# Moving the quantised-activation transpose from DMA to the tensor engine, with a new PSUM layout for the down projection

A Trainium2 kernel in raw Bass, reviewed for correctness before it was run.

## The reference

~~~python
import numpy as np
import jax
import jax.numpy as jnp
def _softmax(x, axis=-1):
    return jax.nn.softmax(x, axis=axis)
def _gelu(x):
    return jax.nn.gelu(x, approximate=True)
def _silu(x):
    return jax.nn.silu(x)
def _sigmoid(x):
    return jax.nn.sigmoid(x)
def _layernorm(x, axis=-1, eps=1e-05):
    m = jnp.mean(x, axis=axis, keepdims=True)
    v = jnp.var(x, axis=axis, keepdims=True)
    return (x - m) / jnp.sqrt(v + eps)
def _scatter_add(tgt, idx, src, axis=0):
    return tgt.at[idx].add(src)
def _segment_sum(src, seg, n):
    return jax.ops.segment_sum(src, seg, n)
kernel_name = 'mk_cond_seq_d1_seqx_r4_0b3fc7'
def setup_inputs(seed: int=0):
    np.random.seed(seed)
    _w = jnp.asarray
    def _rec_inputs():
        import jax
        import jax.numpy as jnp
        _rk = jax.random.key(seed)
        x = -0.0003929 + 0.9999 * jax.random.normal(jax.random.fold_in(_rk, 1), (128, 64, 256), jnp.float32)
        _lenS = 64 - jax.random.randint(jax.random.fold_in(_rk, 7), (128,), 0, max(1, 64 // 4) + 1, jnp.int32)
        _lenS2 = 64 - jax.random.randint(jax.random.fold_in(_rk, 8), (128,), 0, max(1, 64 // 4) + 1, jnp.int32)
        cond_256 = -0.0209273 + 1.04763 * jax.random.normal(jax.random.fold_in(_rk, 11), (128, 64), jnp.float32)
        return (x, cond_256)
    x, cond_256 = _rec_inputs()
    def _L0_cond_setup():
        import jax, jax.numpy as jnp
        import numpy as np
        EPS = 1e-06
        def act_quant(x):
            scale = 127.0 / jnp.clip(jnp.max(jnp.abs(x), axis=-1, keepdims=True), 1e-05, None)
            return jnp.clip(jnp.round(x * scale), -128.0, 127.0) / scale
        def weight_quant(w):
            scale = 1.0 / jnp.clip(jnp.mean(jnp.abs(w)), 1e-05, None)
            return jnp.clip(jnp.round(w * scale), -1.0, 1.0) / scale
        key = jax.random.key(seed)
        k0, k1, k2, k3, k4 = jax.random.split(key, 5)
        B, S, D, FF, C = (4, 1024, 256, 1024, 64)
        return {'x': jax.random.normal(k0, (B, S, D), jnp.float32), 'cond': jax.random.normal(k1, (B, C), jnp.float32), 'norm_w': jax.random.normal(k2, (D, C), jnp.float32) * 0.02, 'up_w': jax.random.normal(k3, (2 * FF, D), jnp.float32) * 0.02, 'down_w': jax.random.normal(k4, (D, FF), jnp.float32) * 0.02}
    _L0_cond_all = _L0_cond_setup()
    _L0_cond_in = {k: v for k, v in _L0_cond_all.items() if k in ('norm_w', 'up_w', 'down_w')}
    del _L0_cond_all
    return {'x': x, 'cond_256': cond_256, 'L0_cond_norm_w': _L0_cond_in['norm_w'], 'L0_cond_up_w': _L0_cond_in['up_w'], 'L0_cond_down_w': _L0_cond_in['down_w']}
def reference(x, cond_256, L0_cond_norm_w, L0_cond_up_w, L0_cond_down_w):
    import jax
    import jax.numpy as jnp
    def _L0_cond_ref(x, cond, norm_w, up_w, down_w):
        import jax, jax.numpy as jnp
        import numpy as np
        EPS = 1e-06
        def act_quant(x):
            scale = 127.0 / jnp.clip(jnp.max(jnp.abs(x), axis=-1, keepdims=True), 1e-05, None)
            return jnp.clip(jnp.round(x * scale), -128.0, 127.0) / scale
        def weight_quant(w):
            scale = 1.0 / jnp.clip(jnp.mean(jnp.abs(w)), 1e-05, None)
            return jnp.clip(jnp.round(w * scale), -1.0, 1.0) / scale
        scale = cond @ norm_w.T + 1.0
        ms = jnp.mean(x * x, axis=-1, keepdims=True)
        h = x * (scale[:, None, :] * jax.lax.rsqrt(ms + EPS))
        u = h @ up_w.T
        val, gate = jnp.split(u, 2, axis=-1)
        h = val * jax.nn.gelu(gate, approximate=False)
        hq = h + jax.lax.stop_gradient(act_quant(h) - h)
        wq = down_w + jax.lax.stop_gradient(weight_quant(down_w) - down_w)
        y = hq @ wq.T
        return y + x
    x = _L0_cond_ref(x, cond_256, L0_cond_norm_w, L0_cond_up_w, L0_cond_down_w)
    return x
_drawn_inputs = setup_inputs
def setup_inputs(seed=0):
    import zlib
    import numpy as np
    out = dict(_drawn_inputs(seed))
    spreads = {}
    factors = {'cond_256': 8.0, 'L0_cond_norm_w': 8.0}
    for name, (base, spread) in spreads.items():
        noise = np.random.default_rng([zlib.crc32(name.encode()), seed]).standard_normal(out[name].shape)
        drawn = base * np.exp(spread * noise) if base else spread * noise
        out[name] = jnp.asarray(drawn.astype(out[name].dtype))
    for name, factor in factors.items():
        out[name] = (out[name] * factor).astype(out[name].dtype)
    return out
~~~

## The kernel before

This version passed the check below.

~~~python
import concourse.bass as bass
from concourse import mybir
from contextlib import ExitStack
def cond_bitlinear_ffn(nc: bass.Bass, x, condT, norm_wT, up_wT, down_wT, out):
    fp32, fp16, bf16 = mybir.dt.float32, mybir.dt.float16, mybir.dt.bfloat16
    int16, int32 = mybir.dt.int16, mybir.dt.int32
    ALU, ACT, AX = mybir.AluOpType, mybir.ActivationFunctionType, mybir.AxisListType
    P = 128
    B, S, D = x.shape
    C = condT.shape[0]
    FF = down_wT.shape[0]
    KD = D // P
    NF = FF // P
    NG = 4
    TOK = NG * P
    NT = B * S // TOK
    G = NT * NG
    BT = TOK // S
    SP_B = P // BT
    CW = 512
    NJ = FF // CW
    VAL, GATE = 0, 1
    AHEAD = 2
    HS, QS, US = 3, 3, 3
    EPS = 1e-6
    QMIN = 1e-5
    TINY = 1e-30
    W_TOP, H_TOP = 2.0 ** 14, 2.0 ** 10
    EXP_BITS = 0x7F800000
    x_tiles = x.rearrange("b s d -> (b s) d").rearrange("(t p n) d -> t p (n d)", p=P, n=NG)
    out_tiles = out.rearrange("b s d -> (b s) d").rearrange("(t p n) d -> t p (n d)", p=P, n=NG)
    scale_dram = nc.dram_tensor("scale_dram", [B, D], fp32).ap()
    ctx = ExitStack()
    with ctx:
        def sb(name, shape, dt):
            return ctx.enter_context(nc.sbuf_tensor(name, shape, dt))
        def pb(name, shape, dt=fp32):
            return ctx.enter_context(nc.psum_tensor(name, shape, dt))
        def sem(name):
            return ctx.enter_context(nc.semaphore(name))
        ident = sb("ident", [P, P], fp32)
        ones = sb("ones", [P, P], fp32)
        half_neg = sb("half_neg", [P, NG], fp32)
        eps = sb("eps", [P, NG], fp32)
        table = sb("table", [P, 1], fp32)
        cond_sb = sb("cond_sb", [C, B], fp32)
        norm_sb = sb("norm_sb", [C, D], fp32)
        cond_rep = sb("cond_rep", [C, BT, SP_B], fp32)
        scale_nat = sb("scale_nat", [P, D], fp32)
        scale_tok = sb("scale_tok", [P, 2, D], fp32)
        smax = sb("smax", [P, 1], fp32)
        wmax = sb("wmax", [P, NJ, KD, 2], fp32)
        top = sb("top", [1, 1 + 2 * NJ], fp32)
        top_low = sb("top_low", [1, 1 + 2 * NJ], fp32)
        top_pow = sb("top_pow", [1, 1 + 2 * NJ], fp32)
        power = sb("power", [P, 1 + 2 * NJ], fp32)
        recip = sb("recip", [P, 1 + 2 * NJ], fp32)
        comp = sb("comp", [P, NJ, 2], fp32)
        w_in = sb("w_in", [P, NJ, KD, 2, CW], fp32)
        w_hi = sb("w_hi", [P, NJ, KD, 2, CW], fp16)
        w_lo = sb("w_lo", [P, NJ, KD, 2, CW], fp16)
        dw = sb("dw", [P, NF, D], fp32)
        dw_abs = sb("dw_abs", [P, NF, D], bf16)
        dw_int = sb("dw_int", [P, NF, D], int16)
        dw_q = sb("dw_q", [P, NF, D], bf16)
        dsum = sb("dsum", [P, 1], fp32)
        dmean = sb("dmean", [P, 1], fp32)
        drec = sb("drec", [P, 1], fp32)
        dmean127 = sb("dmean127", [P, 1], fp32)
        x_sb = sb("x_sb", [P, 4, NG, D], fp32)
        squares_out = sb("squares_out", [P, 2, NG, D], fp32)
        msq = sb("msq", [P, 2, NG], fp32)
        msq_eps = sb("msq_eps", [P, 2, NG], fp32)
        rms = sb("rms", [P, 2, NG], fp32)
        rms_s = sb("rms_s", [P, 2, NG], fp32)
        h = sb("h", [P, 2, D], fp32)
        h_hl = sb("h_hl", [P, 2, 2, D], fp16)
        hT = sb("hT", [P, HS, 2, KD, P], fp16)
        gel = sb("gel", [P, US, CW], fp32)
        act_h = sb("act_h", [P, 2, NJ, CW], fp32)
        tmax = sb("tmax", [P, 2], fp32)
        tclip = sb("tclip", [P, 2], fp32)
        trec = sb("trec", [P, 2], fp32)
        deq = sb("deq", [P, 8], fp32)
        q_int = sb("q_int", [P, 2, FF], int16)
        q_bf = sb("q_bf", [P, 2, FF], bf16)
        qT = sb("qT", [P, QS, NF, P], bf16)
        y_sc = sb("y_sc", [P, 2, D], fp32)
        y_out = sb("y_out", [P, 2, NG, D], fp32)
        ps_gate = [pb(f"ps_gate{i}", [P, CW]) for i in range(US)]
        ps_val = [pb(f"ps_val{i}", [P, CW]) for i in range(US)]
        ps_y = [pb(f"ps_y{i}", [P, CW]) for i in range(2)]
        ps_awake, ps_row, ps_col = ps_gate[0], ps_gate[2], ps_val[2]
        cond_loaded = sem("cond_loaded")
        w_loaded = [[sem(f"w_loaded{j}{k}") for k in range(KD)] for j in range(NJ)]
        dw_loaded = sem("dw_loaded")
        x_loaded = [sem(f"x_loaded{i}") for i in range(4)]
        scale_stored = sem("scale_stored")
        scale_loaded = [sem(f"scale_loaded{i}") for i in range(2)]
        hT_loaded = [sem(f"hT_loaded{i}") for i in range(HS)]
        qT_loaded = [sem(f"qT_loaded{i}") for i in range(QS)]
        y_stored = [sem(f"y_stored{i}") for i in range(2)]
        const_ready = sem("const_ready")
        rms_step = sem("rms_step")
        rms_ready = sem("rms_ready")
        lo_ready = sem("lo_ready")
        y_summed = sem("y_summed")
        setup_step = sem("setup_step")
        rep_ready = sem("rep_ready")
        scale_ready = sem("scale_ready")
        scale0_ready = sem("scale0_ready")
        wmax_ready = sem("wmax_ready")
        smax_ready = sem("smax_ready")
        top_ready = sem("top_ready")
        recip_ready = sem("recip_ready")
        comp_ready = sem("comp_ready")
        wlo_ready = sem("wlo_ready")
        drec_ready = sem("drec_ready")
        dw_ready = sem("dw_ready")
        rms_s_ready = sem("rms_s_ready")
        hmul_ready = sem("hmul_ready")
        h_ready = sem("h_ready")
        tmax_ready = sem("tmax_ready")
        tclip_ready = sem("tclip_ready")
        trec_ready = sem("trec_ready")
        deq_ready = sem("deq_ready")
        qint_ready = sem("qint_ready")
        q_ready = sem("q_ready")
        table_ready = sem("table_ready")
        msq_ready = sem("msq_ready")
        whi_ready = sem("whi_ready")
        hi_ready = sem("hi_ready")
        gelu_ready = sem("gelu_ready")
        dsum_ready = sem("dsum_ready")
        dwint_ready = sem("dwint_ready")
        y_scaled = sem("y_scaled")
        cond_ready = sem("cond_ready")
        row_ready = sem("row_ready")
        spread_ready = sem("spread_ready")
        dtotal_ready = sem("dtotal_ready")
        gate_ready = sem("gate_ready")
        val_ready = sem("val_ready")
        y_ready = sem("y_ready")
        block = ctx.enter_context(nc.Block())
        @block.sync
        def _(sp):
            def load_x(t):
                if t >= 4:
                    sp.wait_ge(y_summed, NG * (t - 3))
                sp.dma_start(x_sb[:, t % 4, :, :].rearrange("p n d -> p (n d)"), x_tiles[t, :, :])\
                    .then_inc(x_loaded[t % 4], 16)
            def load_scale(t):
                if t == 1:
                    sp.wait_ge(scale_stored, 16)
                if t >= 2:
                    sp.wait_ge(hmul_ready, NG * (t - 1))
                rows = scale_dram[BT * t:BT * (t + 1), :].unsqueeze(1).broadcast_to([BT, SP_B, D])
                sp.dma_start(scale_tok[:, t % 2, :], rows).then_inc(scale_loaded[t % 2], 16)
            def turn_h(g):
                sp.wait_ge(lo_ready, g + 1)
                if g >= HS:
                    sp.wait_ge(val_ready, NJ * (g - HS + 1))
                sp.dma_start_transpose(out=hT[:, g % HS, :, :, :].rearrange("p s k t -> p (s k) t"),
                                       in_=h_hl[:, g % 2, :, :].rearrange("p s d -> p (s d)"))\
                    .then_inc(hT_loaded[g % HS], 16)
            def turn_q(g):
                sp.wait_ge(q_ready, g + 1)
                if g >= QS:
                    sp.wait_ge(y_ready, g - QS + 1)
                sp.dma_start_transpose(out=qT[:, g % QS, :, :], in_=q_bf[:, g % 2, :])\
                    .then_inc(qT_loaded[g % QS], 16)
            def store(t):
                sp.wait_ge(y_summed, NG * (t + 1))
                sp.dma_start(out_tiles[t, :, :], y_out[:, t % 2, :, :].rearrange("p n d -> p (n d)"))\
                    .then_inc(y_stored[t % 2], 16)
            sp.dma_start(cond_sb[:, :], condT).then_inc(cond_loaded, 16)
            sp.dma_start(norm_sb[:, :], norm_wT).then_inc(cond_loaded, 16)
            for j in range(NJ):
                for k in range(KD):
                    sp.dma_start(w_in[:, j, k, :, :], up_wT[:, j, k, :, :]).then_inc(w_loaded[j][k], 16)
            sp.wait_ge(scale_ready, 1)
            sp.dma_start(scale_dram, scale_nat[:, :]).then_inc(scale_stored, 16)
            load_x(1)
            turn_h(0)
            turn_h(1)
            sp.dma_start(dw[:, :, :], down_wT.rearrange("(f p) d -> p f d", p=P)).then_inc(dw_loaded, 16)
            load_scale(1)
            load_x(2)
            load_x(3)
            for g in range(G):
                t, n = g // NG, g % NG
                if g + AHEAD < G:
                    turn_h(g + AHEAD)
                if g >= 1:
                    turn_q(g - 1)
                if n == 2 and t + 2 < NT:
                    load_scale(t + 2)
                if n == 3 and t >= 1:
                    store(t - 1)
                    if t + 3 < NT:
                        load_x(t + 3)
            turn_q(G - 1)
            for n in range(NG):
                sp.wait_ge(y_summed, NG * (NT - 1) + n + 1)
                sp.dma_start(out_tiles[NT - 1, :, n * D:(n + 1) * D], y_out[:, (NT - 1) % 2, n, :])\
                    .then_inc(y_stored[(NT - 1) % 2], 16)
            sp.wait_ge(y_stored[0], 16 * (NT // 2))
            sp.wait_ge(y_stored[1], 16 * (NT // 2 - 1 + NG))
        @block.gpsimd
        def _(pool):
            def rms_of(t):
                pool.wait_ge(msq_ready, t + 1)
                nc.gpsimd.tensor_tensor(msq_eps[:, t % 2, :], msq[:, t % 2, :], eps[:, :], ALU.add)\
                    .then_inc(rms_step, 1)
                pool.wait_ge(rms_step, t + 1)
                if t >= 2:
                    pool.wait_ge(rms_s_ready, t - 1)
                nc.gpsimd.tensor_tensor(rms[:, t % 2, :], msq_eps[:, t % 2, :], half_neg[:, :], ALU.pow)\
                    .then_inc(rms_ready, 1)
            def low_part(g):
                pool.wait_ge(hi_ready, g + 1)
                nc.gpsimd.tensor_tensor(h_hl[:, g % 2, 1, :], h[:, g % 2, :], h_hl[:, g % 2, 0, :], ALU.subtract)\
                    .then_inc(lo_ready, 1)
            def sum_y(g):
                t, n = g // NG, g % NG
                if n == 0 and t >= 2:
                    pool.wait_ge(y_stored[t % 2], 16 * (t // 2))
                pool.wait_ge(y_scaled, g + 1)
                nc.gpsimd.tensor_tensor(y_out[:, t % 2, n, :], y_sc[:, g % 2, :], x_sb[:, t % 4, n, :], ALU.add)\
                    .then_inc(y_summed, 1)
            nc.gpsimd.memset(half_neg[:, :], -0.5).then_inc(const_ready, 1)
            nc.gpsimd.memset(eps[:, :], EPS).then_inc(const_ready, 1)
            nc.gpsimd.memset(ident[:, :], 0.0).then_inc(const_ready, 1)
            nc.gpsimd.memset(ones[:, :], 1.0).then_inc(const_ready, 1)
            pool.wait_ge(const_ready, 4)
            nc.gpsimd.affine_select(out=ident[:, :], in_=ident[:, :], compare_op=ALU.not_equal, fill=1.0,
                                    base=0, pattern=[[-1, P]], channel_multiplier=1).then_inc(const_ready, 1)
            rms_of(0)
            low_part(0)
            low_part(1)
            for g in range(G + 3):
                if g + AHEAD < G:
                    low_part(g + AHEAD)
                if g >= 3:
                    sum_y(g - 3)
                if g % NG == 1 and g // NG + 1 < NT:
                    rms_of(g // NG + 1)
        @block.scalar
        def _(act):
            def square(t, n):
                if n == 0:
                    act.wait_ge(x_loaded[t % 4], 16 * (t // 4 + 1))
                    if t >= 2:
                        act.wait_ge(rms_ready, t - 1)
                return nc.scalar.activation(squares_out[:, t % 2, n, :], x_sb[:, t % 4, n, :], ACT.Square, scale=D ** -0.5,
                                            accum_out=msq[:, t % 2, n:n + 1])
            def high_part(g):
                act.wait_ge(hmul_ready, g + 1)
                if g >= 2:
                    act.wait_ge(hT_loaded[(g - 2) % HS], 16 * ((g - 2) // HS + 1))
                nc.scalar.copy(h_hl[:, g % 2, 0, :], h[:, g % 2, :]).then_inc(hi_ready, 1)
            def w_high(j):
                act.wait_ge(recip_ready, 2 + j)
                for s in (GATE, VAL):
                    col = 1 + 2 * j + s
                    nc.scalar.activation(w_hi[:, j, :, s, :], w_in[:, j, :, s, :], ACT.Copy,
                                         scale=recip[:, col:col + 1]).then_inc(whi_ready, 1)
            def gelu(u):
                j = u % NJ
                if u < NJ:
                    act.wait_ge(comp_ready, j + 1)
                if u >= US:
                    act.wait_ge(h_ready, u - US + 1)
                act.wait_ge(gate_ready, u + 1)
                nc.scalar.activation(gel[:, u % US, :], ps_gate[u % US][:, :], ACT.Gelu,
                                     scale=comp[:, j, GATE:GATE + 1]).then_inc(gelu_ready, 1)
            def scale_y(g):
                if g >= 2:
                    act.wait_ge(y_summed, g - 1)
                act.wait_ge(deq_ready, g + 1)
                act.wait_ge(y_ready, g + 1)
                nc.scalar.activation(y_sc[:, g % 2, :], ps_y[g % 2][:, 0:D], ACT.Copy,
                                     scale=deq[:, g % 8:g % 8 + 1]).then_inc(y_scaled, 1)
            nc.scalar.dma_start(x_sb[:, 0, :, :].rearrange("p n d -> p (n d)"), x_tiles[0, :, :])\
                .then_inc(x_loaded[0], 16)
            act.wait_ge(const_ready, 1)
            nc.scalar.activation(table[:, :], half_neg[:, 0:1], ACT.Gelu).then_inc(table_ready, 1)
            for n in range(NG):
                ins = square(0, n)
            ins.then_inc(msq_ready, 1)
            high_part(0)
            high_part(1)
            w_high(0)
            w_high(1)
            for g in range(G + 3):
                if 1 <= g <= G:
                    gelu(NJ * g - 1)
                if g + AHEAD < G:
                    high_part(g + AHEAD)
                if g >= 3:
                    scale_y(g - 3)
                if g == 1:
                    act.wait_ge(dw_loaded, 16)
                    nc.scalar.activation(dw_abs[:, :, :], dw[:, :, :], ACT.Abs, accum_out=dsum[:, :])\
                        .then_inc(dsum_ready, 1)
                if g == 2:
                    act.wait_ge(drec_ready, 1)
                    nc.scalar.activation(dw_int[:, :, :], dw[:, :, :], ACT.Copy, scale=drec[:, 0:1])\
                        .then_inc(dwint_ready, 1)
                t, n = g // NG + 1, g % NG
                if t < NT and n < 2:
                    square(t, 2 * n)
                    ins = square(t, 2 * n + 1)
                    if n == 1:
                        ins.then_inc(msq_ready, 1)
                if g < G:
                    gelu(NJ * g)
        @block.vector
        def _(dve):
            count = [0]
            def chain(ins):
                count[0] += 1
                ins.then_inc(setup_step, 1)
                dve.wait_ge(setup_step, count[0])
            def power_of_two(lo, hi, above):
                chain(nc.vector.tensor_scalar(top_low[:, lo:hi], top[:, lo:hi], TINY, 1.0 / above, ALU.max, ALU.mult))
                nc.vector.tensor_scalar(top_pow[:, lo:hi].bitcast(int32), top_low[:, lo:hi].bitcast(int32), EXP_BITS,
                                        None, ALU.bitwise_and).then_inc(top_ready, 1)
            def take_power(lo, hi, i):
                dve.wait_ge(spread_ready, i + 1)
                chain(nc.vector.tensor_copy(power[:, lo:hi], ps_col[:, lo:hi]))
                nc.vector.reciprocal(recip[:, lo:hi], power[:, lo:hi]).then_inc(recip_ready, 1)
            def scales():
                dve.wait_ge(cond_ready, 1)
                nc.vector.tensor_scalar(scale_nat[:, :], ps_y[0][:, 0:D], 1.0, None, ALU.add).then_inc(scale_ready, 1)
                dve.wait_ge(scale_ready, 1)
                nc.vector.tensor_reduce(smax[:, :], scale_nat[:, :], AX.X, ALU.max, apply_absolute_value=True)\
                    .then_inc(smax_ready, 1)
                nc.vector.tensor_scalar(scale_tok[:, 0, :], ps_y[1][:, 0:D], 1.0, None, ALU.add)\
                    .then_inc(scale0_ready, 1)
            def weight_max(j, k):
                dve.wait_ge(w_loaded[j][k], 16)
                nc.vector.tensor_reduce(wmax[:, j, k, :], w_in[:, j, k, :, :], AX.X, ALU.max,
                                        apply_absolute_value=True).then_inc(wmax_ready, 1)
            def weight_power(j):
                lo, hi = 1 + 2 * j, 3 + 2 * j
                dve.wait_ge(row_ready, 2 + j)
                chain(nc.vector.tensor_reduce(top[:, lo:hi],
                                              ps_row[0:1, :].rearrange("o (k s p) -> o s k p", k=KD, s=2),
                                              AX.XY, ALU.max))
                power_of_two(lo, hi, W_TOP)
                take_power(lo, hi, 1 + j)
            def weight_low(j):
                lo = 1 + 2 * j
                for i, s in enumerate((GATE, VAL)):
                    dve.wait_ge(whi_ready, 2 * j + i + 1)
                    nc.vector.scalar_tensor_tensor(w_lo[:, j, :, s, :], w_in[:, j, :, s, :],
                                                   recip[:, lo + s:lo + s + 1], w_hi[:, j, :, s, :],
                                                   ALU.mult, ALU.subtract).then_inc(wlo_ready, 1)
                dve.wait_ge(recip_ready, 2 + j)
                nc.vector.tensor_scalar(comp[:, j, :], power[:, lo:lo + 2], power[:, 0:1], None, ALU.mult)\
                    .then_inc(comp_ready, 1)
            def scale_rms(t):
                dve.wait_ge(rms_ready, t + 1)
                nc.vector.tensor_scalar(rms_s[:, t % 2, :], rms[:, t % 2, :], recip[:, 0:1], None, ALU.mult)\
                    .then_inc(rms_s_ready, 1)
            def scale_h(g):
                t, n = g // NG, g % NG
                if n == 0:
                    dve.wait_ge(rms_s_ready, t + 1)
                    dve.wait_ge(x_loaded[t % 4], 16 * (t // 4 + 1))
                    if t == 0:
                        dve.wait_ge(scale0_ready, 1)
                    else:
                        dve.wait_ge(scale_loaded[t % 2], 16 * ((t + 1) // 2 if t % 2 else t // 2))
                if g >= 2:
                    dve.wait_ge(lo_ready, g - 1)
                nc.vector.scalar_tensor_tensor(h[:, g % 2, :], x_sb[:, t % 4, n, :], rms_s[:, t % 2, n:n + 1],
                                               scale_tok[:, t % 2, :], ALU.mult, ALU.mult).then_inc(hmul_ready, 1)
            def combine(u):
                g, j = u // NJ, u % NJ
                if u < NJ:
                    dve.wait_ge(comp_ready, j + 1)
                dve.wait_ge(gelu_ready, u + 1)
                dve.wait_ge(val_ready, u + 1)
                nc.vector.scalar_tensor_tensor(act_h[:, g % 2, j, :], ps_val[u % US][:, :], comp[:, j, VAL:VAL + 1],
                                               gel[:, u % US, :], ALU.mult, ALU.mult).then_inc(h_ready, 1)
            def token_scale(g):
                i = g % 2
                dve.wait_ge(h_ready, NJ * (g + 1))
                nc.vector.tensor_reduce(tmax[:, i:i + 1], act_h[:, i, :, :], AX.XY, ALU.max,
                                        apply_absolute_value=True).then_inc(tmax_ready, 1)
                dve.wait_ge(tmax_ready, g + 1)
                nc.vector.tensor_scalar(tclip[:, i:i + 1], tmax[:, i:i + 1], QMIN, None, ALU.max)\
                    .then_inc(tclip_ready, 1)
                dve.wait_ge(tclip_ready, g + 1)
                nc.vector.reciprocal(trec[:, i:i + 1], tclip[:, i:i + 1]).then_inc(trec_ready, 1)
            def dequant_scale(g):
                if g >= 8:
                    dve.wait_ge(y_scaled, g - 7)
                nc.vector.tensor_scalar(deq[:, g % 8:g % 8 + 1], tclip[:, g % 2:g % 2 + 1], dmean127[:, 0:1], None,
                                        ALU.mult).then_inc(deq_ready, 1)
            def quantise(g):
                i = g % 2
                dve.wait_ge(trec_ready, g + 1)
                nc.vector.tensor_scalar(q_int[:, i, :], act_h[:, i, :, :].rearrange("p j c -> p (j c)"),
                                        trec[:, i:i + 1], 127.0, ALU.mult, ALU.mult).then_inc(qint_ready, 1)
                if g >= 2:
                    dve.wait_ge(qT_loaded[(g - 2) % QS], 16 * ((g - 2) // QS + 1))
                dve.wait_ge(qint_ready, g + 1)
                nc.vector.tensor_copy(q_bf[:, i, :], q_int[:, i, :]).then_inc(q_ready, 1)
            def down_weight_mean():
                dve.wait_ge(dtotal_ready, 1)
                chain(nc.vector.tensor_scalar(dmean[:, :], ps_y[1][:, 0:1], 1.0 / (D * FF), QMIN, ALU.mult, ALU.max))
                nc.vector.reciprocal(drec[:, :], dmean[:, :]).then_inc(drec_ready, 1)
                chain(nc.vector.tensor_scalar(dmean127[:, :], dmean[:, :], 1.0 / 127.0, None, ALU.mult))
            def ternary_down_weights():
                dve.wait_ge(dwint_ready, 1)
                nc.vector.tensor_scalar(dw_q[:, :, :], dw_int[:, :, :], 1.0, -1.0, ALU.min, ALU.max)\
                    .then_inc(dw_ready, 1)
            dve.wait_ge(cond_loaded, 32)
            nc.vector.tensor_copy(cond_rep[:, :, :], cond_sb[:, 0:BT].unsqueeze(2).broadcast_to([C, BT, SP_B]))\
                .then_inc(rep_ready, 1)
            scales()
            dve.wait_ge(row_ready, 1)
            chain(nc.vector.tensor_reduce(top[:, 0:1], ps_row[0:1, 0:P], AX.X, ALU.max))
            power_of_two(0, 1, H_TOP)
            take_power(0, 1, 0)
            weight_max(0, 0)
            dve.wait_ge(recip_ready, 1)
            scale_rms(0)
            scale_h(0)
            scale_h(1)
            weight_max(0, 1)
            weight_power(0)
            weight_max(1, 0)
            weight_low(0)
            weight_max(1, 1)
            weight_power(1)
            weight_low(1)
            for g in range(G + 1):
                if g + AHEAD < G:
                    if (g + AHEAD) % NG == 0:
                        scale_rms((g + AHEAD) // NG)
                    scale_h(g + AHEAD)
                if g >= 1:
                    combine(NJ * g - 1)
                    token_scale(g - 1)
                    if g == 2:
                        down_weight_mean()
                        dequant_scale(0)
                    if g >= 2:
                        dequant_scale(g - 1)
                    quantise(g - 1)
                if g < G:
                    combine(NJ * g)
                if g == 2:
                    ternary_down_weights()
        @block.tensor
        def _(pe):
            def keep_awake(n):
                for _ in range(n):
                    nc.tensor.transpose(ps_awake[:, 0:P], ident[:, :], ident[:, :])
            def rows_of(columns):
                for i, col in enumerate(columns):
                    ins = nc.tensor.transpose(ps_row[0:1, i * P:(i + 1) * P], col, ident[:, :])
                ins.then_inc(row_ready, 1)
            def spread(lo, hi, i):
                pe.wait_ge(top_ready, i + 1)
                nc.tensor.matmul(ps_col[:, lo:hi], ones[0:1, :], top_pow[:, lo:hi], start=True, stop=True)\
                    .then_inc(spread_ready, 1)
            def weight_rows(j):
                pe.wait_ge(wmax_ready, KD * (j + 1))
                rows_of([wmax[:, j, k, s:s + 1] for k in range(KD) for s in (VAL, GATE)])
                spread(1 + 2 * j, 3 + 2 * j, 1 + j)
            def project(bank, g, j, s):
                hs = hT[:, g % HS, :, :, :]
                for k in range(KD):
                    nc.tensor.matmul(bank[:, :], hs[:, 0, k, :], w_hi[:, j, k, s, :], start=(k == 0), stop=False)
                    if g == 0 and k == 0:
                        pe.wait_ge(wlo_ready, 2 * j + (1 if s == GATE else 2))
                    nc.tensor.matmul(bank[:, :], hs[:, 0, k, :], w_lo[:, j, k, s, :], start=False, stop=False)
                for k in range(KD):
                    ins = nc.tensor.matmul(bank[:, :], hs[:, 1, k, :], w_hi[:, j, k, s, :], start=False,
                                           stop=(k == KD - 1))
                return ins
            def unit(u):
                g, j = u // NJ, u % NJ
                if u >= US:
                    pe.wait_ge(gelu_ready, u - US + 1)
                if g == 0:
                    pe.wait_ge(whi_ready, 2 * j + 1)
                if j == 0:
                    pe.wait_ge(hT_loaded[g % HS], 16 * (g // HS + 1))
                project(ps_gate[u % US], g, j, GATE).then_inc(gate_ready, 1)
                if u >= US:
                    pe.wait_ge(h_ready, u - US + 1)
                if g == 0:
                    pe.wait_ge(whi_ready, 2 * j + 2)
                project(ps_val[u % US], g, j, VAL).then_inc(val_ready, 1)
            def down(g):
                if g == 0:
                    pe.wait_ge(dw_ready, 1)
                if g >= 2:
                    pe.wait_ge(y_scaled, g - 1)
                pe.wait_ge(qT_loaded[g % QS], 16 * (g // QS + 1))
                for f in range(NF):
                    ins = nc.tensor.matmul(ps_y[g % 2][:, 0:D], qT[:, g % QS, f, :], dw_q[:, f, :], start=(f == 0),
                                           stop=(f == NF - 1))
                ins.then_inc(y_ready, 1)
            pe.wait_ge(const_ready, 5)
            keep_awake(10)
            pe.wait_ge(cond_loaded, 32)
            nc.tensor.matmul(ps_y[0][:, 0:D], cond_sb[:, :], norm_sb[:, :], start=True, stop=True)
            pe.wait_ge(rep_ready, 1)
            nc.tensor.matmul(ps_y[1][:, 0:D], cond_rep[:, :, :].rearrange("c b s -> c (b s)"), norm_sb[:, :],
                             start=True, stop=True).then_inc(cond_ready, 1)
            keep_awake(4)
            pe.wait_ge(smax_ready, 1)
            rows_of([smax[:, :]])
            spread(0, 1, 0)
            keep_awake(16)
            weight_rows(0)
            keep_awake(16)
            weight_rows(1)
            for g in range(G + 2):
                if g < G:
                    for j in range(NJ):
                        unit(NJ * g + j)
                if g == 1:
                    pe.wait_ge(dsum_ready, 1)
                    nc.tensor.matmul(ps_y[1][:, 0:1], ones[:, :], dsum[:, :], start=True, stop=True)\
                        .then_inc(dtotal_ready, 1)
                if g >= 2:
                    down(g - 2)
def chunks_first(up_w):
    ff, k = 512, 128
    w = up_w.reshape(2, up_w.shape[0] // (2 * ff), ff, up_w.shape[1] // k, k)
    return w.transpose(4, 1, 3, 0, 2).copy()
def kernel(x, cond_256, L0_cond_norm_w, L0_cond_up_w, L0_cond_down_w):
    import numpy as _np
    import concourse.bacc as _bacc
    from concourse import mybir as _mybir
    from concourse.bass_utils import run_bass_kernel_spmd as _run
    nc = _bacc.Bacc("TRN2", target_bir_lowering=False, num_devices=1)
    laid_out = {
        "x": _np.ascontiguousarray(x),
        "condT": _np.ascontiguousarray(_np.asarray(cond_256).T),
        "norm_wT": _np.ascontiguousarray(_np.asarray(L0_cond_norm_w).T),
        "up_wT": chunks_first(_np.ascontiguousarray(L0_cond_up_w)),
        "down_wT": _np.ascontiguousarray(_np.asarray(L0_cond_down_w).T),
    }
    args = [nc.dram_tensor(name, a.shape, _mybir.dt.from_np(a.dtype), kind="ExternalInput").ap()
            for name, a in laid_out.items()]
    out = nc.dram_tensor("out", laid_out["x"].shape, _mybir.dt.float32, kind="ExternalOutput").ap()
    cond_bitlinear_ffn(nc, *args, out)
    r = _run(nc, [laid_out], core_ids=[0])
    return r.results[0]["out"]
~~~

## The change

The change replaces the DMA transpose of the quantised activations with eight bf16 transposes on the tensor engine per token group. They land in a one-bank PSUM tensor `ps_q`, and the scalar engine copies that into `qT`. To free the bank, the two 256-column down-projection accumulators become the two halves of a single 2 KiB PSUM tensor. The aim is to take the DMA round trip and the sync queue off the path between quantisation and the down projection.

~~~diff
--- before.py
+++ after.py
@@ -38,8 +38,9 @@
             return ctx.enter_context(nc.psum_tensor(name, shape, dt))
         def sem(name):
             return ctx.enter_context(nc.semaphore(name))
         ident = sb("ident", [P, P], fp32)
+        ident_bf = sb("ident_bf", [P, P], bf16)
         ones = sb("ones", [P, P], fp32)
         half_neg = sb("half_neg", [P, NG], fp32)
         eps = sb("eps", [P, NG], fp32)
         table = sb("table", [P, 1], fp32)
@@ -88,20 +89,22 @@
         y_sc = sb("y_sc", [P, 2, D], fp32)
         y_out = sb("y_out", [P, 2, NG, D], fp32)
         ps_gate = [pb(f"ps_gate{i}", [P, CW]) for i in range(US)]
         ps_val = [pb(f"ps_val{i}", [P, CW]) for i in range(US)]
-        ps_y = [pb(f"ps_y{i}", [P, CW]) for i in range(2)]
+        ps_both = pb("ps_y", [P, 2, D])
+        ps_y = [ps_both[:, i, :] for i in range(2)]
+        ps_q = pb("ps_q", [P, NF, P], bf16)
         ps_awake, ps_row, ps_col = ps_gate[0], ps_gate[2], ps_val[2]
         cond_loaded = sem("cond_loaded")
         w_loaded = [[sem(f"w_loaded{j}{k}") for k in range(KD)] for j in range(NJ)]
         dw_loaded = sem("dw_loaded")
         x_loaded = [sem(f"x_loaded{i}") for i in range(4)]
         scale_stored = sem("scale_stored")
         scale_loaded = [sem(f"scale_loaded{i}") for i in range(2)]
         hT_loaded = [sem(f"hT_loaded{i}") for i in range(HS)]
-        qT_loaded = [sem(f"qT_loaded{i}") for i in range(QS)]
         y_stored = [sem(f"y_stored{i}") for i in range(2)]
         const_ready = sem("const_ready")
+        identb_ready = sem("identb_ready")
         rms_step = sem("rms_step")
         rms_ready = sem("rms_ready")
         lo_ready = sem("lo_ready")
         y_summed = sem("y_summed")
@@ -140,8 +143,10 @@
         dtotal_ready = sem("dtotal_ready")
         gate_ready = sem("gate_ready")
         val_ready = sem("val_ready")
         y_ready = sem("y_ready")
+        qturned = sem("qturned")
+        qT_ready = sem("qT_ready")
         block = ctx.enter_context(nc.Block())
         @block.sync
         def _(sp):
             def load_x(t):
@@ -162,14 +167,8 @@
                     sp.wait_ge(val_ready, NJ * (g - HS + 1))
                 sp.dma_start_transpose(out=hT[:, g % HS, :, :, :].rearrange("p s k t -> p (s k) t"),
                                        in_=h_hl[:, g % 2, :, :].rearrange("p s d -> p (s d)"))\
                     .then_inc(hT_loaded[g % HS], 16)
-            def turn_q(g):
-                sp.wait_ge(q_ready, g + 1)
-                if g >= QS:
-                    sp.wait_ge(y_ready, g - QS + 1)
-                sp.dma_start_transpose(out=qT[:, g % QS, :, :], in_=q_bf[:, g % 2, :])\
-                    .then_inc(qT_loaded[g % QS], 16)
             def store(t):
                 sp.wait_ge(y_summed, NG * (t + 1))
                 sp.dma_start(out_tiles[t, :, :], y_out[:, t % 2, :, :].rearrange("p n d -> p (n d)"))\
                     .then_inc(y_stored[t % 2], 16)
@@ -190,17 +189,14 @@
             for g in range(G):
                 t, n = g // NG, g % NG
                 if g + AHEAD < G:
                     turn_h(g + AHEAD)
-                if g >= 1:
-                    turn_q(g - 1)
                 if n == 2 and t + 2 < NT:
                     load_scale(t + 2)
                 if n == 3 and t >= 1:
                     store(t - 1)
                     if t + 3 < NT:
                         load_x(t + 3)
-            turn_q(G - 1)
             for n in range(NG):
                 sp.wait_ge(y_summed, NG * (NT - 1) + n + 1)
                 sp.dma_start(out_tiles[NT - 1, :, n * D:(n + 1) * D], y_out[:, (NT - 1) % 2, n, :])\
                     .then_inc(y_stored[(NT - 1) % 2], 16)
@@ -234,8 +230,10 @@
             nc.gpsimd.memset(ones[:, :], 1.0).then_inc(const_ready, 1)
             pool.wait_ge(const_ready, 4)
             nc.gpsimd.affine_select(out=ident[:, :], in_=ident[:, :], compare_op=ALU.not_equal, fill=1.0,
                                     base=0, pattern=[[-1, P]], channel_multiplier=1).then_inc(const_ready, 1)
+            pool.wait_ge(const_ready, 5)
+            nc.gpsimd.tensor_copy(ident_bf[:, :], ident[:, :]).then_inc(identb_ready, 1)
             rms_of(0)
             low_part(0)
             low_part(1)
             for g in range(G + 3):
@@ -273,14 +271,19 @@
                     act.wait_ge(h_ready, u - US + 1)
                 act.wait_ge(gate_ready, u + 1)
                 nc.scalar.activation(gel[:, u % US, :], ps_gate[u % US][:, :], ACT.Gelu,
                                      scale=comp[:, j, GATE:GATE + 1]).then_inc(gelu_ready, 1)
+            def take_q(g):
+                act.wait_ge(qturned, g + 1)
+                if g >= QS:
+                    act.wait_ge(y_ready, g - QS + 1)
+                nc.scalar.copy(qT[:, g % QS, :, :], ps_q[:, :, :]).then_inc(qT_ready, 1)
             def scale_y(g):
                 if g >= 2:
                     act.wait_ge(y_summed, g - 1)
                 act.wait_ge(deq_ready, g + 1)
                 act.wait_ge(y_ready, g + 1)
-                nc.scalar.activation(y_sc[:, g % 2, :], ps_y[g % 2][:, 0:D], ACT.Copy,
+                nc.scalar.activation(y_sc[:, g % 2, :], ps_y[g % 2], ACT.Copy,
                                      scale=deq[:, g % 8:g % 8 + 1]).then_inc(y_scaled, 1)
             nc.scalar.dma_start(x_sb[:, 0, :, :].rearrange("p n d -> p (n d)"), x_tiles[0, :, :])\
                 .then_inc(x_loaded[0], 16)
             act.wait_ge(const_ready, 1)
@@ -296,8 +299,10 @@
                 if 1 <= g <= G:
                     gelu(NJ * g - 1)
                 if g + AHEAD < G:
                     high_part(g + AHEAD)
+                if 2 <= g <= G + 1:
+                    take_q(g - 2)
                 if g >= 3:
                     scale_y(g - 3)
                 if g == 1:
                     act.wait_ge(dw_loaded, 16)
@@ -331,13 +336,13 @@
                 chain(nc.vector.tensor_copy(power[:, lo:hi], ps_col[:, lo:hi]))
                 nc.vector.reciprocal(recip[:, lo:hi], power[:, lo:hi]).then_inc(recip_ready, 1)
             def scales():
                 dve.wait_ge(cond_ready, 1)
-                nc.vector.tensor_scalar(scale_nat[:, :], ps_y[0][:, 0:D], 1.0, None, ALU.add).then_inc(scale_ready, 1)
+                nc.vector.tensor_scalar(scale_nat[:, :], ps_y[0], 1.0, None, ALU.add).then_inc(scale_ready, 1)
                 dve.wait_ge(scale_ready, 1)
                 nc.vector.tensor_reduce(smax[:, :], scale_nat[:, :], AX.X, ALU.max, apply_absolute_value=True)\
                     .then_inc(smax_ready, 1)
-                nc.vector.tensor_scalar(scale_tok[:, 0, :], ps_y[1][:, 0:D], 1.0, None, ALU.add)\
+                nc.vector.tensor_scalar(scale_tok[:, 0, :], ps_y[1], 1.0, None, ALU.add)\
                     .then_inc(scale0_ready, 1)
             def weight_max(j, k):
                 dve.wait_ge(w_loaded[j][k], 16)
                 nc.vector.tensor_reduce(wmax[:, j, k, :], w_in[:, j, k, :, :], AX.X, ALU.max,
@@ -405,9 +410,9 @@
                 dve.wait_ge(trec_ready, g + 1)
                 nc.vector.tensor_scalar(q_int[:, i, :], act_h[:, i, :, :].rearrange("p j c -> p (j c)"),
                                         trec[:, i:i + 1], 127.0, ALU.mult, ALU.mult).then_inc(qint_ready, 1)
                 if g >= 2:
-                    dve.wait_ge(qT_loaded[(g - 2) % QS], 16 * ((g - 2) // QS + 1))
+                    dve.wait_ge(qturned, g - 1)
                 dve.wait_ge(qint_ready, g + 1)
                 nc.vector.tensor_copy(q_bf[:, i, :], q_int[:, i, :]).then_inc(q_ready, 1)
             def down_weight_mean():
                 dve.wait_ge(dtotal_ready, 1)
@@ -497,24 +502,33 @@
                     pe.wait_ge(h_ready, u - US + 1)
                 if g == 0:
                     pe.wait_ge(whi_ready, 2 * j + 2)
                 project(ps_val[u % US], g, j, VAL).then_inc(val_ready, 1)
+            def turn_q(g):
+                if g == 0:
+                    pe.wait_ge(identb_ready, 1)
+                if g >= 1:
+                    pe.wait_ge(qT_ready, g)
+                pe.wait_ge(q_ready, g + 1)
+                for f in range(NF):
+                    ins = nc.tensor.transpose(ps_q[:, f, :], q_bf[:, g % 2, f * P:(f + 1) * P], ident_bf[:, :])
+                ins.then_inc(qturned, 1)
             def down(g):
                 if g == 0:
                     pe.wait_ge(dw_ready, 1)
                 if g >= 2:
                     pe.wait_ge(y_scaled, g - 1)
-                pe.wait_ge(qT_loaded[g % QS], 16 * (g // QS + 1))
+                pe.wait_ge(qT_ready, g + 1)
                 for f in range(NF):
-                    ins = nc.tensor.matmul(ps_y[g % 2][:, 0:D], qT[:, g % QS, f, :], dw_q[:, f, :], start=(f == 0),
+                    ins = nc.tensor.matmul(ps_y[g % 2], qT[:, g % QS, f, :], dw_q[:, f, :], start=(f == 0),
                                            stop=(f == NF - 1))
                 ins.then_inc(y_ready, 1)
             pe.wait_ge(const_ready, 5)
             keep_awake(10)
             pe.wait_ge(cond_loaded, 32)
-            nc.tensor.matmul(ps_y[0][:, 0:D], cond_sb[:, :], norm_sb[:, :], start=True, stop=True)
+            nc.tensor.matmul(ps_y[0], cond_sb[:, :], norm_sb[:, :], start=True, stop=True)
             pe.wait_ge(rep_ready, 1)
-            nc.tensor.matmul(ps_y[1][:, 0:D], cond_rep[:, :, :].rearrange("c b s -> c (b s)"), norm_sb[:, :],
+            nc.tensor.matmul(ps_y[1], cond_rep[:, :, :].rearrange("c b s -> c (b s)"), norm_sb[:, :],
                              start=True, stop=True).then_inc(cond_ready, 1)
             keep_awake(4)
             pe.wait_ge(smax_ready, 1)
             rows_of([smax[:, :]])
@@ -530,8 +544,10 @@
                 if g == 1:
                     pe.wait_ge(dsum_ready, 1)
                     nc.tensor.matmul(ps_y[1][:, 0:1], ones[:, :], dsum[:, :], start=True, stop=True)\
                         .then_inc(dtotal_ready, 1)
+                if 1 <= g <= G:
+                    turn_q(g - 1)
                 if g >= 2:
                     down(g - 2)
 def chunks_first(up_w):
     ff, k = 512, 128
~~~

## The check

The check is the build for the chip, then a run in the instruction-level simulator with its race detector on. The run must end, and the outputs must be finite and agree with the reference within bounds. The ways it can end:

A. it passes
B. a data race: two accesses to the same memory (SBUF, PSUM or DRAM) that nothing orders, a PSUM bank conflict among them
C. a semaphore race: a wait that different increments can meet, or an increment or clear that is not ordered with a wait and can change what the wait sees
D. deadlock or hang: instructions wait on each other for ever, whether the build finds the cycle, the simulator stops, or the run times out
E. NaN or inf turns up in an output or on the way
F. wrong values: finite, but they differ from the reference by more than the check allows
G. a read of memory that was never written or still holds another tile's data, or an access out of bounds
H. the build refuses the kernel: no space, an operand or instruction that the hardware rules do not allow, or a check of the builder such as low-precision accumulation
I. the chip stops the program with an error

## The review, before the run

Sizes: G = 64, NT = 16, NJ = 2, NF = 8, D = 256, HS = QS = US = 3.

**PSUM space.** Three `ps_gate` banks, three `ps_val` banks, `ps_both` (2 × 256 × 4 = 2048 bytes) and `ps_q` (8 × 128 × 2 = 2048 bytes) make exactly eight banks. SBUF gains 256 bytes per partition on a total near 130 KiB.

**`ps_q`.** The tensor engine writes it in `turn_q(g)` and the scalar engine reads it in `take_q(g)`. `act.wait_ge(qturned, g + 1)` orders the read. `pe.wait_ge(qT_ready, g)` holds the next write until `take_q(g-1)` has finished. Safe.

**`qT`.** `take_q(g)` overwrites the slot of group g-3 after `act.wait_ge(y_ready, g - QS + 1)`, so `down(g-3)` has finished. `down(g)` waits `qT_ready >= g+1`. Safe.

**`q_bf`.** `quantise(g)` now waits `qturned >= g-1`, which means `turn_q(g-2)` has completed. Safe.

**`ident_bf`.** It is copied after `const_ready` reaches 5 and published by `identb_ready`, which `turn_q(0)` awaits. Safe.

**Layout and numerics.** `ps_q[p, f, t]` equals `q_bf[t, f*128+p]`, the layout the DMA transpose produced. Integers up to 127 are exact in bf16. Transpose input, identity and output are all bf16. Each row is contiguous and even, so the two-byte pair writes land correctly.

**Deadlock.** Tensor iteration i needs `take_q(i-2)` from scalar iteration i. That needs `turn_q(i-2)` from tensor iteration i-1 and `gelu(2i-1)`, whose `unit(2i-1)` is also in iteration i-1. `quantise(i-1)` needs only `turn_q(i-3)`. At i = 1 the order is `dtotal`, then `turn_q(0)`. `down(0)` waits for `dw_ready`, whose chain through `drec_ready` and `dwint_ready` contains no later tensor step. No cycle. Each new semaphore has one incrementing engine and ends at 64, or at 1 for `identb_ready`.

**Accumulate bits.** A `start=True` in one half clears the bits of the whole bank. Down groups run one after another on the tensor engine, and the data of the finished half stays. No partial sum is lost. The setup matmuls and `dtotal` are complete single-matmul groups.

**The shared `ps_y` bank: least trusted.** Each `ps_y` buffer used to own a bank, so `pe.wait_ge(y_scaled, g - 1)` in `down(g)` was enough. It protects the same half by waiting for `scale_y(g-2)`. Now `ps_y = [ps_both[:, i, :] for i in range(2)]` puts both halves in one bank on all 128 partitions.

`down(g)` writes one half and `scale_y(g-1)` reads the other on the scalar engine. The read waits `y_ready >= g`, so it follows `down(g-1)`. Nothing makes `down(g)` wait for that read; doing so would need `y_scaled >= g`.

Indirect orders do not close the gap. `down(g)` waits on `qT_ready >= g+1`, signalled by `take_q(g)`. In scalar iteration g+2, `take_q(g)` comes immediately before `scale_y(g-1)`. `turn_q(g+1)` needs `q_ready`, which reaches back only to `gelu(2g+3)`, earlier in that same scalar iteration. The units of tensor iteration g+2 need gelus only up to `gelu(2g+2)`. The pair is unordered from g = 1 onward.

In steady state the tensor engine's units and transposes probably let the read finish first. The tail removes that slack. Tensor iteration 65 contains only `down(63)`, which is released by `take_q(63)`. The scalar engine's next instruction is `scale_y(62)`, needing `down(62)` but not `down(63)`. Eight matmuls into the upper half and a 256-column read of the lower half then run together.

The Trainium skill's "PSUM — Partial Sum Buffer" page says two engines on the same bank and quadrant at once collide even at disjoint columns, and that accesses must be guarded by bank rather than by address. The earlier code had no unordered same-bank pair: `ps_row`, `ps_col` and the `dtotal` column are each ordered through semaphores. Its pass therefore says nothing in favour of this sharing. The remaining doubt is whether the detector compares banks or only bytes.

Chances: A 0.23, B 0.67, C 0.01, D 0.02, E 0.01, F 0.02, G 0.01, H 0.02, I 0.01.

Forecast: B

## The result

The version failed with a data race.

~~~text
PsumBankConflict: PSUM bank conflict (core 0): PE WRITE(ps_y) and the earlier Activation READ(ps_y) both use PSUM bank 6, partitions 0-31, and nothing orders them: the earlier instruction is Activation instruction #31 and engine PE is only synchronized with Activation instructions through #30. Two engines may not access one 2048-byte PSUM bank within the same 32-partition quadrant at the same time, reads included and whether or not their bytes overlap (here partitions 0-127 on Activation and 0-127 on PE): the bank is one single-ported RAM per partition and the hardware does not arbitrate. On trn2 the NEFF runs to completion and NRT reports TRAINIUM_NC_ERROR_TYPE_PSUM_COLLISION (NRT_EXEC_COMPLETED_WITH_ERR, code 1004), a colliding read can return corrupted data and a colliding Activation or DVE write is mostly dropped; measured for every pairing of a PE write, an Activation read or write and a DVE read or write in one block, clean across quadrants and across banks. Order the two with a semaphore wait, or put them on different banks. (neuron-cc's scheduler fences such pairs, in a pass concourse does not run; Tile serializes the accesses to each PSUM bank.)
Prior Instruction I-771 : ACT Activation wait:S[y_ready]>=1 out=[dt.float32@y_sc_set:[[512, 128], [1, 256]]] in=[dt.float32@ps_y_set:[[512, 128], [1, 256]], 0, dt.float32@deq_set:[[8, 128], [1, 1]], 0] func=ActivationFunctionType.Copy  update:S[y_scaled]++1
Current Instruction I-3546 :  PE Matmult wait:S[qT_ready]>=2 out=[dt.float32@ps_y_set+256:[[512, 128], [1, 256]]] in=[dt.bfloat16@dw_q_set:[[2048, 128], [1, 256]], dt.bfloat16@qT_set+1024:[[3072, 128], [1, 128]]] start_tensor_calc=True stop_tensor_calc=False tile_size=(128, 128) tile_position=(0, 0) 
~~~

## The repair

A later version passed the same check. Against the failing version:

~~~diff
--- before.py
+++ after.py
@@ -515,8 +515,8 @@
             def down(g):
                 if g == 0:
                     pe.wait_ge(dw_ready, 1)
-                if g >= 2:
-                    pe.wait_ge(y_scaled, g - 1)
+                if g >= 1:
+                    pe.wait_ge(y_scaled, g)
                 pe.wait_ge(qT_ready, g + 1)
                 for f in range(NF):
                     ins = nc.tensor.matmul(ps_y[g % 2], qT[:, g % QS, f, :], dw_q[:, f, :], start=(f == 0),
~~~

## Why

The cause is the new PSUM layout combined with a wait that did not change. `ps_both = pb("ps_y", [P, 2, D])` is 2 × 256 × 4 = 2048 bytes per partition, exactly one bank. `ps_y = [ps_both[:, i, :] for i in range(2)]` makes the two accumulators halves of that bank. Three gate banks and three value banks come first, so it is bank 6, as the tool says. Before the change each `ps_y` buffer was a `[P, CW]` tensor with a bank to itself.

`down(g)` kept `if g >= 2:` and `pe.wait_ge(y_scaled, g - 1)`. That proves `scale_y(g-2)` has finished, the last reader of the same half. It says nothing about `scale_y(g-1)`, which reads the other half, now in the same bank. For g = 1 there is no such wait at all.

The message is that case. The current instruction waits for `qT_ready` to reach 2, writes at `ps_y_set+256` and reads `qT_set+1024`. A `qT` slot holds 8 × 128 = 1024 elements, so this is slot 1, and `start_tensor_calc=True` marks the first matmul of `down(1)`. The prior instruction waits for `y_ready` to reach 1 and reads `ps_y_set` at offset 0: it is `scale_y(0)`.

In trip 3 of the scalar loop, `take_q(1)` stands directly before `scale_y(0)`. `down(1)` waits for the first and not the second.

The instruction numbers agree. Counting the scalar DMA as 1:
- the table activation is 2, four squares reach 6, two `high_part` calls 8 and four `w_high` activations 12;
- trip 0 adds four, reaching 16;
- trip 1 adds six, reaching 22;
- trip 2 adds five, reaching 27;
- in trip 3, `gelu(5)` is 28, `high_part(5)` 29, `take_q(1)` 30 and `scale_y(0)` 31.

The tensor engine is synchronized through #30, and the conflict is with #31.

The repair replaces the two lines with `if g >= 1:` and `pe.wait_ge(y_scaled, g)`. Each `scale_y` increments `y_scaled` once, in order, so the value g means `scale_y(g-1)` has finished its read. This also implies the old condition for `scale_y(g-2)`.

In the other direction, `scale_y(g)` already waits for `y_ready` to reach g + 1. From `down(0)` on, the down groups and the scalar reads of the bank now alternate strictly. That is a real ordering, so it cures the fault rather than quieting the check.

It adds no cycle. `scale_y(g-1)` needs `down(g-1)`, `dequant_scale(g-1)`, `y_summed` at g - 2 and the instructions ahead of it in the scalar queue, `take_q(g)` the last of them, and none of these needs `down(g)`. The later version passed the check.

The rest of the change has no part in this fault: `turn_q`, `take_q`, `ident_bf` and the `q_bf` wait on `qturned`. The repair leaves them alone. Giving each half its own bank again is not open in this layout, since 3 + 3 + 1 + 1 banks use all eight.

The evidence does not settle whether the two accesses would overlap in time at g = 1 or at any later trip. It also does not show what the added wait costs in speed.

## On a chip

It can do harm whenever the two accesses overlap. The Trainium skill's "PSUM — Partial Sum Buffer" page measures a tensor-engine write against a scalar-engine read of one bank and quadrant, disjoint columns included, as raising `PSUM_COLLISION` with status 1004 and mostly returning wrong data to the reader. Whether this kernel's timing produces the overlap is not run.

## The review in hindsight

The review was right in both place and letter. The deciding step was comparing what `pe.wait_ge(y_scaled, g - 1)` protects, the same half, with what the new layout requires, the whole bank. It then followed the indirect order through `qT_ready` and found that it ends one scalar instruction short: "`take_q(g)` comes immediately before `scale_y(g-1)`". The tool states that same gap as #30 against #31. The review also named the missing condition, `y_scaled >= g`, which is the repair.

Its remarks on timing carried less than their length suggests. It looked to the tail, `down(63)` against `scale_y(62)`, for the likely overlap. The report came at the first unordered pair, `down(1)` against `scale_y(0)`, and rests on missing order. The review had already said "The pair is unordered from g = 1 onward", which was enough.

The doubt it kept, whether the detector compares banks or only bytes, is answered by the message: "whether or not their bytes overlap".

## What to carry to other kernels

When two PSUM buffers that each had a bank are packed into one, recheck every wait that guarded them. A wait that protects the reuse of one half does not by itself order a write there against a read of the other half by another engine. For each access to the bank, read or write, find the latest earlier access to any part of it by each other engine, reads included, and check that a semaphore value covers it. A wait on the instruction just before that read in the reader's queue does not cover the read.
